# A change to a kernel

A Trainium2 kernel in raw Bass. Each change is traced through the code before it is run; then its result is given, and at the end why.

## The inputs

From the reference program:

~~~python
kernel_name = 'mk_gnn_ffn_d1_gnn_r8_e6b54f'
_drawn_inputs = setup_inputs
def setup_inputs(seed: int=0):
    np.random.seed(seed)
    _w = jnp.asarray
    def _rec_inputs():
        import jax
        import jax.numpy as jnp
        _gk = jax.random.key(seed)
        x = -0.0006008 + 1.001 * jax.random.normal(jax.random.fold_in(_gk, 1), (6250, 256), jnp.float32)
        src = jax.random.randint(jax.random.fold_in(_gk, 2), (100000,), 0, 6250, jnp.int32)
        dst = jax.random.randint(jax.random.fold_in(_gk, 3), (100000,), 0, 6250, jnp.int32)
        _o = jnp.argsort(dst, stable=True)
        src = src[_o]
        dst = dst[_o]
        return (x, src, dst)
    x, src, dst = _rec_inputs()
    def _L0_gnn_setup():
        import jax, jax.numpy as jnp
        import numpy as np
        N_NODES = 1250
        N_EDGES = 40000
        D_IN = 256
        D_OUT = 256
        key = jax.random.key(seed)
        k1, k2, k3, k4 = jax.random.split(key, 4)
        x = jax.random.normal(k1, (N_NODES, D_IN), dtype=jnp.float32)
        edge_index = jax.random.randint(k2, (2, N_EDGES), 0, N_NODES, dtype=jnp.int64)
        weight = jax.random.normal(k3, (2 * D_IN, D_OUT), dtype=jnp.float32) / np.sqrt(2 * D_IN)
        bias = jax.random.normal(k4, (D_OUT,), dtype=jnp.float32)
        return {'x': x, 'edge_index': edge_index, 'weight': weight, 'bias': bias}
    _L0_gnn_all = _L0_gnn_setup()
    _L0_gnn_in = {k: v for k, v in _L0_gnn_all.items() if k in ('weight', 'bias')}
    del _L0_gnn_all
    def _L0_ffn_setup():
        import math
        import jax, jax.numpy as jnp
        import numpy as np
        CAPACITY_FACTOR = 1.25
        key = jax.random.key(seed)
        ks = jax.random.split(key, 5)
        B, L, D, F, E = (8, 1024, 256, 1024, 8)
        h = jax.random.normal(ks[0], (B, L, D), dtype=jnp.float32)
        gate_w = jax.random.normal(ks[1], (D, E), dtype=jnp.float32) * 0.02
        gate_b = jnp.zeros((E,), dtype=jnp.float32)
        w1 = jax.random.normal(ks[2], (E, D, F), dtype=jnp.float32) * (1.0 / math.sqrt(D))
        b1 = jnp.zeros((E, F), dtype=jnp.float32)
        w2 = jax.random.normal(ks[3], (E, F, D), dtype=jnp.float32) * (1.0 / math.sqrt(F))
        b2 = jnp.zeros((E, D), dtype=jnp.float32)
        return {'h': h, 'gate_w': gate_w, 'gate_b': gate_b, 'w1': w1, 'b1': b1, 'w2': w2, 'b2': b2}
    _L0_ffn_all = _L0_ffn_setup()
    _L0_ffn_in = {k: v for k, v in _L0_ffn_all.items() if k in ('gate_w', 'gate_b', 'w1', 'b1', 'w2', 'b2')}
    del _L0_ffn_all
    return {'x': x, 'src': src, 'dst': dst, 'L0_gnn_weight': _L0_gnn_in['weight'], 'L0_gnn_bias': _L0_gnn_in['bias'], 'L0_ffn_gate_w': _L0_ffn_in['gate_w'], 'L0_ffn_gate_b': _L0_ffn_in['gate_b'], 'L0_ffn_w1': _L0_ffn_in['w1'], 'L0_ffn_b1': _L0_ffn_in['b1'], 'L0_ffn_w2': _L0_ffn_in['w2'], 'L0_ffn_b2': _L0_ffn_in['b2']}
def setup_inputs(seed=0):
    import zlib
    import numpy as np
    out = dict(_drawn_inputs(seed))
    spreads = {'L0_ffn_gate_b': (0.0, 0.1), 'L0_ffn_b1': (0.0, 0.8), 'L0_ffn_b2': (0.0, 0.8)}
    factors = {}
    for name, (base, spread) in spreads.items():
        noise = np.random.default_rng([zlib.crc32(name.encode()), seed]).standard_normal(out[name].shape)
        drawn = base * np.exp(spread * noise) if base else spread * noise
        out[name] = jnp.asarray(drawn.astype(out[name].dtype))
    for name, factor in factors.items():
        out[name] = (out[name] * factor).astype(out[name].dtype)
    return out
~~~

## The kernel

This version passes the check below. Parts that the changes do not touch are left out, as marked.

~~~python
import numpy as np
import concourse.bass as bass
from concourse import mybir
from contextlib import ExitStack
FP32 = mybir.dt.float32
BF16 = mybir.dt.bfloat16
I32 = mybir.dt.int32
I16 = mybir.dt.int16
ALU = mybir.AluOpType
ACT = mybir.ActivationFunctionType
AX = mybir.AxisListType.X
P = 128
N = 6250
D = 256
E_EDGES = 100000
NB = -(-N // P)
LAST = N - (NB - 1) * P
TQ = 4
QE = TQ * P
QH = 98
NQ = 2 * QH
QS = 4
# ... lines 23 to 28 stand in the diff
ROWSA = (FULLQ - QH) // 16 * 16
NG = NB // XG
EX = 8
# ... lines 32 to 36 left out
SLOTS = CH * P
ROW = 260
C_OFF, C_RSTD, C_GATE, C_NODE = D, D + 1, D + 2, D + 3
EPS = 1e-5
AW = D + 1
TRIPS = NQ // QS
C0 = EX + 1
TABW = 2 * TRIPS + 6
# ... lines 45 to 53 left out
def gnn_moe_layer(nc, x, src, dst, gnn_w, gnn_b, gate_w, gate_b, w1, b1, w2, b2, out):
    ds = bass.ds
    xn_d = nc.dram_tensor("xn_d", (N, D), FP32, kind="Internal").ap()
# ... lines 57 to 59 left out
    with ctx:
        def sb(name, shape, dt):
            return ctx.enter_context(nc.sbuf_tensor(name, shape, dt))
        def pb(name, shape):
            return ctx.enter_context(nc.psum_tensor(name, shape, FP32))
        def sem(name):
            return ctx.enter_context(nc.semaphore(name))
        w1_sb = sb("w1_sb", [P, KD, EX * F], FP32)
# ... lines 68 to 75 stand in the diff
        tri = sb("tri", [P, P], BF16)
        ones = sb("ones", [P, P], BF16)
        lane = sb("lane", [P, P], BF16)
        block0 = sb("block0", [P, NB], FP32)
        node_id = sb("node_id", [P, NB], FP32)
# ... lines 81 to 84 left out
        off1 = sb("off1", [P, NB], FP32)
        rstd1 = sb("rstd1", [P, NB], FP32)
        gw_sb = sb("gw_sb", [P, 2 * KD, D], FP32)
        gb_sb = sb("gb_sb", [P, D], FP32)
# ... lines 89 to 99 stand in the diff
        xb = sb("xb", [P, D], FP32)
        cat = sb("cat", [P, 2 * D], FP32)
        cat_t = sb("cat_t", [P, 2 * KD, P], FP32)
        row = sb("row", [P, ROW], FP32)
        slot = sb("slot", [P, 1], I32)
# ... lines 105 to 116 left out
        sent = sb("sent", [P, ROW], FP32)
        xl = sb("xl", [P, D], FP32)
        w1_flat = w1_sb[:, :, :].rearrange("p k f -> p (k f)")
        w2_flat = w2_sb[:, :, :].rearrange("p j f -> p (j f)")
        def carve(flat, at, n):
            return flat[:, at:at + n]
        XW = XG * D
        xin = [carve(w1_flat, g * XW, XW) for g in range(NG)]
        at = NG * XW
# ... lines 126 to 130 left out
        at = 0
        dst_i = carve(w2_flat, at, 2 * QE).bitcast(I32)
        src_i = carve(w2_flat, at + 2 * QE, 2 * QE).bitcast(I32)
        dst_f = carve(w2_flat, at + 4 * QE, 2 * QE)
        src_f = carve(w2_flat, at + 6 * QE, 2 * QE)
# ... lines 136 to 144 stand in the diff
        ps_y = pb("ps_y", [P, 512])
        ps_h = pb("ps_h", [P, 512])
        ps_t = pb("ps_t", [P, JF, P])
# ... lines 148 to 152 left out
        pool_step = sem("pool_step")
        pool_turn = sem("pool_turn")
# ... lines 155 to 166 left out
        xn_out = sem("xn_out")
        stage_f = sem("stage_f")
        edges_t = sem("edges_t")
# ... lines 170 to 175 stand in the diff
        gathered = [sem(f"gathered{s}") for s in range(2 * TQ)]
# ... lines 177 to 183 stand in the diff
        xb_in = sem("xb_in")
        xb_free = sem("xb_free")
        cat_ready = sem("cat_ready")
# ... lines 187 to 229 left out
        def _(sp):
            def load_x(g):
                blocks = XG if g < NG - 1 else XG - 1
                pieces = ((0, 4), (4, XG)) if g == 0 else ((0, blocks),)
                for lo, hi in pieces:
                    sp.dma_start(xin[g][:, lo * D:hi * D].rearrange("p (b d) -> p b d", d=D),
                                 x[ds((g * XG + lo) * P, (hi - lo) * P), :].rearrange("(b p) d -> p b d", p=P)
                                 ).then_inc(xin_rest if lo else xin_in[g], 16)
# ... lines 238 to 241 left out
            def store_xn(g):
# ... lines 243 to 245 left out
                if g == NG - 1:
                    for lo, hi in ((0, LASTA), (LASTA, LAST)):
                        sp.dma_start(xn_d[(NB - 1) * P + lo:(NB - 1) * P + hi, :],
                                     xin[g][lo:hi, (XG - 1) * D:XG * D]).then_inc(xn_out, 16)
            load_x(0)
            sp.wait_ge(stage_clear, 2)
            for dram, staged in ((dst, dst_i), (src, src_i)):
                sp.dma_start(staged[0:QH, 0:QE],
                             dram[0:QH * QE].rearrange("(p e) -> p e", e=QE)).then_inc(stage_in, 16)
                sp.dma_start(staged[0:ROWSA, QE:2 * QE],
                             dram[QH * QE:(QH + ROWSA) * QE].rearrange("(p e) -> p e", e=QE)).then_inc(stage_in, 16)
# ... lines 257 to 286 left out
            last, end, t_reg = (sp.alloc_register(n) for n in ("last_node_slot", "chunk_end", "slot"))
# ... lines 288 to 306 left out
            def load_ys(u, kept=False):
                sp.load(code, ctab[0:1, ds(u, 1), :])
                first = sp.snap(code[0], min_val=0, max_val=EX * SLOTS)
# ... lines 310 to 326 left out
            def trip(t, node=True, chunk=True, known=None, rows=P, next_known=None, next_rows=P, next_node=True,
# ... lines 328 to 340 left out
                if chunk:
                    sp.wait_ge(xc_ready, u + 1)
                    sp.sem_inc(sp_turn, 1)
                    next_rows_in(t, u, prev)
                    load_ys(u)
            sp.wait_ge(qtab_ready, 2)
            sp.wait_ge(x1_out, 16)
            sp.sem_inc(sp_turn, 1)
# ... lines 349 to 351 left out
            with sp.Fori(0, EX - 1) as t:
                trip(t, chunk=False, weights=True)
                sp.wait_ge(disp_out, 16 * (t + 1))
                sp.sem_inc(sp_turn, 1)
# ... lines 356 to 360 left out
            with sp.Fori(0, PAIRS) as u:
# ... lines 362 to 366 left out
                sp.sem_inc(sp_turn, 1)
# ... lines 368 to 382 left out
            sp.sem_inc(sp_turn, 1)
# ... lines 384 to 389 left out
            sp.sem_inc(sp_turn, 1)
        @block.gpsimd
        def _(pool):
            pool.memset(xin[NG - 1][:, (XG - 1) * D:XG * D], 0.0).then_inc(stage_clear, 1)
            pool.wait_ge(stage_clear, 2)
            for dram, staged in ((dst, dst_i), (src, src_i)):
                pool.dma_start(staged[ROWSA:ROWSA + 1, QE:2 * QE],
                               dram[(QH + ROWSA) * QE:FULLQ * QE].rearrange("(p e) -> p e", p=1)).then_inc(tail_in, 16)
                pool.dma_start(staged[FULLQ - QH:FULLQ - QH + 1, QE:QE + TAIL],
                               dram[FULLQ * QE:E_EDGES].rearrange("(p e) -> p e", p=1)).then_inc(tail_in, 16)
# ... lines 400 to 405 left out
            pool.memset(ring[:, :, D:AW], 1.0).then_inc(pool_step, 1)
            pool.wait_ge(pool_step, 1)
# ... lines 408 to 417 left out
            pool.memset(sm[:, :], 0.0)
            pool.memset(row[:, :], 0.0)
# ... lines 420 to 425 stand in the diff
            pool.iota(rev[:, :], [[-1, EX]], base=EX, channel_multiplier=0, allow_small_or_imprecise_dtypes=True)
            pool.iota(rev9[:, :], [[-1, EX]], base=EX + RV, channel_multiplier=0,
                      allow_small_or_imprecise_dtypes=True)
            pool.iota(tabs[0][:, 0:2 * TABW], [[1, 2 * TABW]], base=0, channel_multiplier=0,
# ... lines 430 to 432 left out
            pool.tensor_copy(dst_f[0:QH, :], dst_i[0:QH, :])
            pool.tensor_copy(src_f[0:QH, :], src_i[0:QH, :]).then_inc(stage_f, 1)
            for view, dram in ((gb_sb[:, :], gnn_b.rearrange("(a n) -> a n", a=1).to_broadcast((P, D))),
                               (gateb_sb[:, :], gate_b.rearrange("(a n) -> a n", a=1).to_broadcast((P, EX))),
# ... lines 437 to 444 stand in the diff
                pool.wait_ge(ring_free, (t * QS + k) * TQ + j + 1)
                pool.sem_inc(pool_turn, 1)
                pool.indirect_dma_start(
                    ring[:, (k % 2) * TQ + j, 0:D], None, xn_d[:, :],
                    bass.IndirectOffsetOnAxis(ap=idx[:, k * TQ + j:k * TQ + j + 1], axis=0)
                ).then_inc(gathered[(k % 2) * TQ + j], 16)
            def dispatch(t, rows=P, fill=False):
                pool.wait_ge(x1_out, 16)
                if fill:
                    pool.sem_inc(pool_turn, 1)
                    pool.wait_ge(fill_out, 16 * (t + 1))
                    pool.sem_inc(pool_turn, 1)
                pool.wait_ge(row_ready, t + 1)
                pool.sem_inc(pool_turn, 1)
# ... lines 459 to 461 left out
            def results(t):
                pool.wait_ge(res_ready, late_slot(t) + 1)
                pool.sem_inc(pool_turn, 1)
# ... lines 465 to 472 left out
            def replay(r):
                s, use = r % NRB, r // NRB
                pool.wait_ge(replay_in[s], 16 * (use + 1))
                pool.sem_inc(pool_turn, 1)
# ... lines 477 to 484 left out
            def quad(t, k):
                for j in range(TQ):
                    gather(t, k, j)
# ... lines 488 to 506 left out
            pool.wait_ge(ring_free, 2 * TQ + NQ * TQ)
# ... lines 508 to 521 left out
            pool.sem_inc(pool_turn, 1)
# ... lines 523 to 531 left out
        def _(act):
# ... lines 533 to 538 left out
            def rstd_start(first, groups):
                lo, hi = first * XG, (first + groups) * XG
                act.wait_ge(var1_ready, first + groups)
# ... lines 542 to 548 stand in the diff
                                   ps[:, 0:TQ, 0:QH], ACT.Copy).then_inc(edges_copied, 1)
            act.wait_ge(edges_t, 5)
            act.activation(b1_t[:, :], ps_a[:, 0, 0:EX * JF], ACT.Copy).then_inc(edges_copied, 1)
            for g in range(NG):
                act.wait_ge(rstd_ready, g // 2 + 1)
                for b in range(XA):
                    c = g * XG + b
                    last = act.activation(xin[g][:, b * D:(b + 1) * D], xin[g][:, b * D:(b + 1) * D], ACT.Identity,
                                          scale=rstd1[:, c:c + 1], bias=off1[:, c:c + 1])
                last.then_inc(xn_act, 1)
                if g % 2 and g + 1 < NG:
                    rstd_start(g + 1, min(2, NG - g - 1))
# ... lines 561 to 566 stand in the diff
            code = [act.alloc_register(n) for n in ("chunk_row", "chunk_expert")]
            last, end, t_reg = (act.alloc_register(n) for n in ("last_node_slot", "chunk_end", "slot"))
            def prepare_node(t, known=None):
                if known is None:
                    act.load([blk], ntab[0:1, ds(t, 1)])
# ... lines 572 to 576 left out
                act.activation(cat[:, D:2 * D], acc[:, ds(known * AW, D)], ACT.Identity, scale=sm[:, 21:22]
                               ).then_inc(cat_ready, 1)
            def late_trip(t, node=True, prev=True, next_node=True, next_known=None):
                u = late_slot(t)
                c = u + 1
                if prev:
                    act.wait_ge(xl_ps, t + 1)
                    act.activation(cat_t[:, 0:KD, :], ps_a[:, 0:KD, :], ACT.Copy).then_inc(xlt_ready, 1)
                    exponent(t)
                    out_bias(c)
                if node:
                    act.wait_ge(cat_ps, t + 1)
                    act.activation(cat_t[:, :, :], ps_a[:, :, :], ACT.Copy).then_inc(catt_ready, 1)
# ... lines 590 to 593 left out
                act.activation(xc_t, ps_t[:, 0:KD, :], ACT.Copy).then_inc(xct_ready, 1)
# ... lines 595 to 613 left out
            def exponent(t):
# ... lines 615 to 619 left out
                act.activation(sent[:, :], row[:, :], ACT.Copy).then_inc(exp_ready, 1)
# ... lines 621 to 634 left out
            def hidden(c, h, ps=ps_h):
                act.wait_ge(hid_ps, 2 * c - 1 + h)
                act.activation(hid[:, h * 512:(h + 1) * 512], ps[:, :], ACT.Copy).then_inc(hid_ready, 1)
# ... lines 638 to 650 left out
            def trip(t, up=None, next_known=None):
                act.wait_ge(xl_ps, t + 1)
                act.activation(cat_t[:, 0:KD, :], ps_a[:, 0:KD, :], ACT.Copy).then_inc(xlt_ready, 1)
# ... lines 654 to 660 left out
                act.activation(cat_t[:, :, :], ps_a[:, :, :], ACT.Copy).then_inc(catt_ready, 1)
                if up is not None:
                    act.wait_ge(xc_ps, c)
                    act.activation(xc_t, ps_t[:, 0:KD, :], ACT.Copy).then_inc(xct_ready, 1)
# ... lines 665 to 667 left out
                act.wait_ge(ring_free, (t * QS + 2) * TQ + 2 * TQ)
# ... lines 669 to 698 left out
            with act.While(lambda: act.snap(t_reg) < act.snap(end)):
                late_trip(act.snap(t_reg, min_val=TRIPS, max_val=NSLOTS - 1), node=False, prev=False)
                act.reg_add(t_reg, t_reg, 1)
            out_bias(act.snap(t_reg) - LATE + 1)
        @block.tensor
        def _(pe):
# ... lines 705 to 717 stand in the diff
                    last.then_inc(edges_t, 1)
            pe.wait_ge(b1_in, 16)
# ... lines 720 to 766 stand in the diff
                c = u + 1
                def load_expert():
# ... lines 769 to 776 stand in the diff
                        last_ = pe.transpose(ps_a[:, k, :], cat[:, k * P:(k + 1) * P], ident[:, :])
                    last_.then_inc(cat_ps, 1)
# ... lines 779 to 783 left out
                def linear(h):
# ... lines 785 to 791 left out
                def up(h):
# ... lines 793 to 796 left out
                    to = ps_q[0] if h and not quads else ps_h
# ... lines 798 to 822 left out
                def gate():
# ... lines 824 to 833 left out
                def steps(*parts_):
                    def run():
                        for on, f, *args in parts_:
# ... lines 837 to 855 stand in the diff
                if quads:
                    for k in range(QS):
                        quad(t, k, plan[k])
                else:
                    steps((prev, gate), (node, cat_transposes), (chunk, load_expert), (node, linear, 0),
# ... lines 861 to 867 stand in the diff
            with pe.Fori(0, PAIRS) as u:
                trip(u * 2 + C0, u, up_half=True)
                trip(u * 2 + (C0 + 1), u, down_half=True)
            pe.load([last], ends[0:1, 0:1])
# ... lines 872 to 878 left out
            pe.load([end], ends[0:1, 1:2])
            with pe.While(lambda: pe.snap(t_reg) < pe.snap(end)):
                trip(pe.snap(t_reg, min_val=TRIPS, max_val=NSLOTS - 1), quads=False, node=False, prev=False)
# ... lines 882 to 891 stand in the diff
                dve.tensor_reduce(qmm[0:QH, 0:2], rows, AX, ALU.min)
                dve.tensor_reduce(qmm[0:QH, 2:4], rows, AX, ALU.max)
                dve.drain()
# ... lines 895 to 909 stand in the diff
                dve.drain()
                dve.tensor_reduce(ta[:, 0:TRIPS], ps_b[0:1, 0:NQ].rearrange("o (u k) -> o u k", k=QS), AX, ALU.min)
# ... lines 912 to 942 left out
                dve.tensor_copy(ends[:, 0:1], last_f[:, :]).then_inc(qtab_ready, 1)
# ... lines 944 to 950 left out
            def stats(g):
# ... lines 952 to 960 left out
                for b in range(XG):
                    last = dve.bn_aggr(mv1[:, o + 2 * b:o + 2 * b + 2], bn1[:, b * 6:(b + 1) * 6])
                last.then_inc(var1_ready, 1)
                dve.drain()
            def rstds(first, groups):
                lo, hi = first * XG, (first + groups) * XG
                var, mean, r, tmp = mv1[:, 2 * lo + 1:2 * hi:2], mv1[:, 2 * lo:2 * hi:2], nt1[:, lo:hi], ln1[:, lo:hi]
                dve.wait_ge(ln1_ready, first // 2 + 1)
# ... lines 969 to 976 left out
                dve.scalar_tensor_tensor(out=off1[:, lo:hi], in0=mean, scalar=-1.0, in1=rstd1[:, lo:hi],
                                         op0=ALU.mult, op1=ALU.mult).then_inc(rstd_ready, 1)
# ... lines 979 to 985 left out
            dve.memset(src_i[ROWSA:QH, QE:2 * QE], 0).then_inc(stage_clear, 1)
# ... lines 987 to 990 left out
            rstds(0, 2)
            for g in range(NG):
# ... lines 993 to 1050 stand in the diff
                    return dve.snap(blk, min_val=0, max_val=NB - 2)
                return known
            def prepare_node(t, known=None):
# ... lines 1054 to 1059 left out
            def chains(*steps):
                steps = [list(c) for c in steps if c]
# ... lines 1062 to 1069 left out
            def finish_row(t):
# ... lines 1071 to 1085 left out
                def s4():
                    dve.tensor_tensor(slot[:, :], sm[:, 23:24], sm[:, 24:25], ALU.add).then_inc(row_ready, 1)
                return [s0, s1, s2, s3, s4]
            def new_row(t, known):
                def s0():
# ... lines 1091 to 1093 left out
                    dve.scalar_tensor_tensor(out=row[:, 0:D], in0=ps_a[:, 0:KD, :].rearrange("p k d -> p (k d)"),
                                             scalar=sm[:, 6:7], in1=xb[:, :],
                                             op0=ALU.mult, op1=ALU.add).then_inc(xb_free, 1)
                    dve.tensor_copy(row[:, C_NODE:C_NODE + 1], node_id[:, ds(known, 1)])
                def s1():
                    dve.tensor_tensor(row[:, 0:D], row[:, 0:D], gb_sb[:, :], ALU.add).then_inc(x1_ready, 1)
# ... lines 1100 to 1119 left out
            def route(t):
# ... lines 1121 to 1124 left out
                def s1():
                    dve.tensor_reduce(sm[:, 16:17], g8[:, 0, :], AX, ALU.min).then_inc(logit_ready, 1)
# ... lines 1127 to 1131 left out
                def s4():
                    dve.tensor_scalar(hot[:, :], rev9[:, :], sm[:, 25:26], valid[:, ds(t, 1)],
                                      ALU.is_equal, ALU.mult).then_inc(hot_ready, 1)
                    dve.tensor_scalar(sm[:, 19:20], sm[:, 25:26], valid[:, ds(t, 1)], None, ALU.mult)
                return [s0, s1, s2, s3, s4]
            def choose(u, whole=True):
                least = float(P) if whole else 1.0
                have, cand, hit, take, full = (g8[0:1, r, :] for r in (4, 5, 4, 7, 7))
# ... lines 1140 to 1166 left out
                def s8():
                    dve.sem_inc(code_ready, 1)
                return [s0] + ([top_up] if whole else []) + [s1, s2, s3, s4, s5, s6, s7, s8]
            def result(u, t=None):
                c = u + 1
                y, keep, lim = b2_b, cat[:, 0:D], cat[:, D:2 * D]
                def s0():
# ... lines 1174 to 1177 left out
                    dve.scalar_tensor_tensor(out=y[:, :], in0=ps_y[:, 0:D], scalar=ys[:, C_GATE:C_GATE + 1],
                                             in1=b2_b[:, :], op0=ALU.mult, op1=ALU.add).then_inc(y_read, 1)
# ... lines 1180 to 1191 left out
                def s7():
                    dve.sem_inc(res_ready, 1)
# ... lines 1194 to 1206 left out
            def late_trip(t, known=None, node=True, prev=True, next_node=True, next_known=None):
# ... lines 1208 to 1211 left out
                chains(result(u, t if node else None), finish_row(t) if prev else [])
                chains(new_row(t, known) if node else [])
                if node:
                    dve.drain()
# ... lines 1216 to 1226 stand in the diff
                trip(t, pick=-1)
            with dve.Fori(0, PAIRS) as u:
# ... lines 1229 to 1236 stand in the diff
            with dve.While(lambda: dve.snap(t_reg) + 1 < dve.snap(last)):
                late_trip(dve.snap(t_reg, min_val=TRIPS, max_val=TABW - 4))
                dve.reg_add(t_reg, t_reg, 1)
            late_trip(dve.snap(t_reg, min_val=TRIPS, max_val=TABW - 4), next_known=NB - 1)
# ... lines 1241 to 1284 left out
~~~

## The check

Each version is built for the chip and then run in the instruction-level simulator with its race detector on. The run must end, and the outputs must be finite and agree with the reference within bounds. A version can fail by a data race, a semaphore race, a deadlock, NaN or inf, wrong values, a read of memory that it has not written, or a refusal by the build. The simulator fills memory that was never written with NaN and refuses most reads of bytes that still belong to an earlier tile.

## Change 1, to the kernel above

~~~diff
--- before.py
+++ after.py
@@ -23,6 +23,8 @@
 FULLQ = E_EDGES // QE
 TAIL = E_EDGES - FULLQ * QE
 PAD_DST = 16383
+GN = 32
+GB = P // GN
 XG = 7
 XA = 6
 LASTA = LAST // 16 * 16
@@ -68,8 +70,8 @@
         w2_sb = sb("w2_sb", [P, JF, EX * D], FP32)
         acc = sb("acc", [P, NB * AW], FP32)
         ring = sb("ring", [P, 2 * TQ, AW], FP32)
-        dst_t = sb("dst_t", [P, NQ + 3, TQ], I16)
-        src_t = sb("src_t", [P, NQ + 3, TQ], I16)
+        dst_t = sb("dst_t", [P, NQ + 1, TQ], I16)
+        src_t = sb("src_t", [P, NQ + 2, TQ], I16)
         idx = sb("idx", [P, QS * TQ], I32)
         sel = sb("sel", [P, 2, TQ, P], FP32)
         ident = sb("ident", [P, P], FP32)
@@ -89,11 +91,12 @@
         gatew_sb = sb("gatew_sb", [P, KD, EX], FP32)
         gateb_sb = sb("gateb_sb", [P, EX], FP32)
         b1_t = sb("b1_t", [P, EX * JF], FP32)
-        qtab = sb("qtab", [1, NQ + QS, 2], I16)
+        qtab = sb("qtab", [1, NQ + 1, 2], I16)
+        mask = sb("mask", [P, 2, GB], FP32)
         ntab = sb("ntab", [1, TABW], I16)
         valid = sb("valid", [P, TABW], FP32)
         ctab = sb("ctab", [1, NSLOTS, 2], I16)
-        ends = sb("ends", [1, 2], I16)
+        ends = sb("ends", [1, 3], I16)
         last_f = sb("last_f", [1, 1], FP32)
         seen = sb("seen", [P, EX], FP32)
         taken = sb("taken", [1, EX], FP32)
@@ -136,9 +139,17 @@
         at -= 2 * QE
         qmm = carve(w2_flat, at + 10 * QE, 4)
         qmi = carve(w2_flat, at + 10 * QE + 8, 4).bitcast(I32)
-        qmf = carve(w2_flat, at + 10 * QE + 16, 4)
-        tabs = [carve(w2_flat, at + 10 * QE + 32 + i * 2 * TABW, 2 * TABW)[0:1, :] for i in range(4)]
-        one_row = carve(w2_flat, at + 10 * QE + 32 + 8 * TABW, P)[0:1, :]
+        qmf = carve(w2_flat, at + 10 * QE + 16, 6)
+        qgi = carve(w2_flat, at + 10 * QE + 24, 4).bitcast(I32)
+        qsi = carve(w2_flat, at + 10 * QE + 28, 2).bitcast(I32)
+        qvi = carve(w2_flat, at + 10 * QE + 30, 2).bitcast(I32)
+        qlo = carve(w2_flat, at + 10 * QE + 32, 2)
+        qb = carve(w2_flat, at + 10 * QE + 34, 4)
+        qfirst = carve(w2_flat, at + 10 * QE + 38, 2)
+        qsf = carve(w2_flat, at + 10 * QE + 40, 2)
+        vmax = carve(w2_flat, at + 10 * QE + 42, 1)[0:1, :]
+        tabs = [carve(w2_flat, at + 10 * QE + 48 + i * 2 * TABW, 2 * TABW)[0:1, :] for i in range(4)]
+        one_row = carve(w2_flat, at + 10 * QE + 48 + 8 * TABW, P)[0:1, :]
         ps_q = [pb(f"ps_q{i}", [P, 512]) for i in range(2)]
         ps_a = pb("ps_a", [P, 4, P])
         ps_b = pb("ps_b", [P, 512])
@@ -170,6 +181,13 @@
         edges_copied = sem("edges_copied")
         qblocks = sem("qblocks")
         qrow = sem("qrow")
+        qbase = sem("qbase")
+        dst_folded = sem("dst_folded")
+        extra_idx = sem("extra_idx")
+        extra_in = sem("extra_in")
+        extra_sel = sem("extra_sel")
+        extra_visit = sem("extra_visit")
+        extra_added = sem("extra_added")
         qtab_ready = sem("qtab_ready")
         weights_in = sem("weights_in")
         idx_ready = sem("idx_ready")
@@ -177,7 +195,6 @@
         ring_free = sem("ring_free")
         sel_ready = sem("sel_ready")
         visit_done = sem("visit_done")
-        acc_done = sem("acc_done")
         vrow = sem("vrow")
         valid_ps = sem("valid_ps")
         valid_ready = sem("valid_ready")
@@ -420,6 +437,11 @@
             pool.memset(hid[:, 0:C_NODE], 0.0)
             pool.memset(hid[:, C_NODE:C_NODE + 1], float(FAR)).then_inc(filler, 1)
             pool.memset(xb[:, :], 0.0)
+            pool.memset(mask[:, 0, :], 1.0)
+            pool.memset(mask[:, 1, :], 0.0)
+            for g in range(1, GB):
+                pool.memset(mask[0:g * GN, 0, g:g + 1], 0.0)
+                pool.memset(mask[0:g * GN, 1, g:g + 1], 1.0)
             pool.iota(lane[:, :], [[1, P]], base=0, channel_multiplier=0, allow_small_or_imprecise_dtypes=True)
             pool.iota(block0[:, :], [[P, NB]], base=0, channel_multiplier=0, allow_small_or_imprecise_dtypes=True)
             pool.iota(node_id[:, :], [[P, NB]], base=0, channel_multiplier=1, allow_small_or_imprecise_dtypes=True)
@@ -437,8 +459,35 @@
                                (gw_sb[:, :, :], gnn_w.rearrange("(k p) n -> p k n", p=P)),
                                (gatew_sb[:, :, :], gate_w.rearrange("(k p) n -> p k n", p=P))):
                 pool.dma_start(view, dram).then_inc(const_in, 16)
+            pool.wait_ge(qbase, 1)
+            for h in range(2):
+                low = dst_i.bitcast(FP32)[0:QH, h * QE:(h + 1) * QE]
+                full = dst_f[0:QH, h * QE:(h + 1) * QE]
+                pool.tensor_scalar(low, dst_i[0:QH, h * QE:(h + 1) * QE], qlo[0:QH, h:h + 1], float(-P),
+                                   ALU.is_lt, ALU.mult)
+                pool.tensor_scalar(full, full, qfirst[0:QH, h:h + 1], None, ALU.subtract)
+                pool.drain()
+                pool.tensor_tensor(full, full, low, ALU.add).then_inc(dst_folded, 1)
             pool.wait_ge(xn_out, 16 * (NG + 2))
             last, end, t_reg = (pool.alloc_register(n) for n in ("last_node_slot", "chunk_end", "slot"))
+            def extra_windows():
+                v, v_end, i = (pool.alloc_register(m) for m in ("window", "window_end", "extra"))
+                pool.wait_ge(qtab_ready, 1)
+                pool.sem_inc(pool_turn, 1)
+                pool.load([v_end], ends[0:1, 2:3])
+                pool.reg_mov(v, 1)
+                pool.reg_mov(i, 1)
+                with pool.While(lambda: pool.snap(v) < pool.snap(v_end)):
+                    with pool.Fori(0, NQ) as q:
+                        pool.wait_ge(extra_idx, pool.snap(i))
+                        pool.sem_inc(pool_turn, 1)
+                        for j in range(TQ):
+                            pool.indirect_dma_start(
+                                ring[:, j, 0:D], None, xn_d[:, :],
+                                bass.IndirectOffsetOnAxis(ap=idx[:, j:j + 1], axis=0)).then_inc(extra_in, 16)
+                        pool.reg_add(i, i, 1)
+                    pool.reg_add(v, v, 1)
+            extra_windows()
             def gather(t, k, j):
                 if j == 0 and k % 2 == 0:
                     pool.wait_ge(idx_ready, t * 2 + (k // 2 + 1))
@@ -542,7 +591,7 @@
                 rsqrt_start(nt1[:, lo:hi], mv1[:, 2 * lo + 1:2 * hi:2], ln1[:, lo:hi], eps_t[:, :]
                             ).then_inc(ln1_ready, 1)
             rstd_start(0, 2)
-            for m, to in enumerate((dst_t, src_t)):
+            for m, to in enumerate((src_t, dst_t)):
                 for h, ps in enumerate((ps_a, ps_t)):
                     act.wait_ge(edges_t, 2 * m + h + 1)
                     act.activation(to[:, h * QH:(h + 1) * QH, :].rearrange("p q j -> p j q"),
@@ -561,6 +610,21 @@
             def gather_rows(t, half):
                 act.activation(idx[:, half * 2 * TQ:(half + 1) * 2 * TQ].rearrange("p (q j) -> p q j", j=TQ),
                                src_t[:, ds(t * QS + half * 2, 2), :], ACT.Copy).then_inc(idx_ready, 1)
+            def extra_windows():
+                v, v_end, i = (act.alloc_register(m) for m in ("window", "window_end", "extra"))
+                act.wait_ge(qtab_ready, 1)
+                act.load([v_end], ends[0:1, 2:3])
+                act.reg_mov(v, 1)
+                act.reg_mov(i, 1)
+                with act.While(lambda: act.snap(v) < act.snap(v_end)):
+                    with act.Fori(0, NQ) as q:
+                        act.wait_ge(extra_added, act.snap(i))
+                        act.activation(idx[:, 0:TQ].rearrange("p (q j) -> p q j", j=TQ), src_t[:, ds(q, 1), :], ACT.Copy
+                                       ).then_inc(extra_idx, 1)
+                        act.reg_add(i, i, 1)
+                    act.reg_add(v, v, 1)
+                act.wait_ge(extra_added, act.snap(i))
+            extra_windows()
             gather_rows(0, 0)
             act.wait_ge(valid_ready, 1)
             blk = act.alloc_register("node_block")
@@ -705,13 +769,14 @@
             pe.sem_inc(ring_free, 2 * TQ)
             pe.sem_inc(xl_ps, 1)
             pe.sem_inc(y_ready, 1)
-            pe.sem_inc(visit_done, 2)
+            pe.sem_inc(visit_done, 1)
             pe.wait_ge(consts, 1)
             pe.wait_ge(stage_f, 1)
-            for m, staged in enumerate((dst_f, src_f)):
+            for m, staged in enumerate((src_f, dst_f)):
                 for h, ps in enumerate((ps_a, ps_t)):
                     if m:
                         pe.wait_ge(edges_copied, h + 1)
+                        pe.wait_ge(dst_folded, h + 1)
                     for j in range(TQ):
                         last = pe.transpose(ps[:, j, 0:QH], staged[0:QH, h * QE + j * P:h * QE + (j + 1) * P],
                                             ident[0:QH, 0:QH])
@@ -720,47 +785,46 @@
             pe.wait_ge(edges_copied, 3)
             pe.transpose(ps_a[:, 0, 0:EX * JF], b1_r, ident[0:EX * JF, 0:EX * JF]).then_inc(edges_t, 1)
             pe.wait_ge(qblocks, 1)
-            for m in range(4):
-                last = pe.matmul(ps_b[0:1, m * QH:(m + 1) * QH], qmf[0:QH, m:m + 1], ident[0:QH, 0:QH],
+            for m in range(6):
+                to = ps_b[0:1, m * QH:(m + 1) * QH] if m < 4 else ps_h[0:1, (m - 4) * QH:(m - 3) * QH]
+                last = pe.matmul(to, qmf[0:QH, m:m + 1], ident[0:QH, 0:QH],
                                  start=True, stop=True)
             last.then_inc(qrow, 1)
             pe.wait_ge(vrow, 1)
             pe.matmul(ps_b[:, 0:TABW], one_row[:, 0:P], tabs[3][:, 0:TABW], start=True, stop=True
                       ).then_inc(valid_ps, 1)
-            n = pe.alloc_register("visits")
-            b = pe.alloc_register("visit_block")
-            pe.reg_mov(n, 0)
-            ends_of = [pe.alloc_register("first_block"), pe.alloc_register("last_block")]
             code = [pe.alloc_register(m) for m in ("chunk_row", "chunk_expert")]
             last, end, t_reg = (pe.alloc_register(m) for m in ("last_node_slot", "chunk_end", "slot"))
             pe.wait_ge(qtab_ready, 2)
-            def visit(t, k, s, final, between=()):
-                ps = ps_q[s]
+            def extra_windows():
+                v, v_end, i = (pe.alloc_register(m) for m in ("window", "window_end", "extra"))
+                pe.load([v_end], ends[0:1, 2:3])
+                pe.reg_mov(v, 1)
+                pe.reg_mov(i, 1)
+                with pe.While(lambda: pe.snap(v) < pe.snap(v_end)):
+                    with pe.Fori(0, NQ) as q:
+                        pe.wait_ge(extra_sel, pe.snap(i))
+                        pe.wait_ge(extra_in, 16 * TQ * pe.snap(i))
+                        for j in range(TQ):
+                            mm = pe.matmul(ps_q[0][:, 0:AW], sel[:, 0, j, :], ring[:, j, 0:AW],
+                                           start=(j == 0), stop=(j == TQ - 1))
+                        mm.then_inc(extra_visit, 1)
+                        pe.reg_add(i, i, 1)
+                    pe.reg_add(v, v, 1)
+            extra_windows()
+            def quad(t, k, between):
+                ps = ps_q[k % 2]
+                pe.wait_ge(sel_ready, t * QS + k + 1)
                 for j in range(TQ):
                     pe.wait_ge(gathered[(k % 2) * TQ + j], 16 * (2 * t + k // 2 + 1))
-                    mm = pe.matmul(ps[:, 0:AW], sel[:, s, j, :], ring[:, (k % 2) * TQ + j, 0:AW],
+                    mm = pe.matmul(ps[:, 0:AW], sel[:, k % 2, j, :], ring[:, (k % 2) * TQ + j, 0:AW],
                                    start=(j == 0), stop=(j == TQ - 1), skip_group_check=True)
-                    if final:
-                        mm.then_inc(ring_free, 1)
+                    mm.then_inc(ring_free, 1)
                     if j == TQ - 1:
-                        if final:
-                            mm = pe.matmul(ps[:, AW + 1:AW + 2], ones[:, :], ones[:, 0:1], start=True, stop=True,
-                                           skip_group_check=True)
-                        mm.then_inc(visit_done, 1)
+                        pe.matmul(ps[:, AW + 1:AW + 2], ones[:, :], ones[:, 0:1], start=True, stop=True,
+                                  skip_group_check=True).then_inc(visit_done, 1)
                     if j < len(between):
                         between[j]()
-            def quad(t, k, between):
-                pe.reg_mov(b, ends_of[0])
-                with pe.While(lambda: pe.snap(b) < pe.snap(ends_of[1])):
-                    pe.wait_ge(sel_ready, pe.snap(n) + 2)
-                    pe.wait_ge(acc_done, pe.snap(n) + 2)
-                    visit(t, k, (k + 1) % 2, False)
-                    pe.reg_add(n, n, 1)
-                    pe.reg_add(b, b, 1)
-                pe.wait_ge(sel_ready, pe.snap(n) + 1)
-                pe.wait_ge(acc_done, pe.snap(n) + 1)
-                visit(t, k, k % 2, True, between)
-                pe.reg_add(n, n, 1)
             def trip(t, u=None, quads=True, node=True, prev=True, up_half=False, down_half=False, rows=P):
                 chunk = not quads
                 u = late_slot(t) if u is None else u
@@ -769,8 +833,6 @@
                     pe.load(code, ctab[0:1, ds(u, 1), :])
                 def expert():
                     return pe.snap(code[1], min_val=0, max_val=EX - 1)
-                def load_quad(k):
-                    pe.load(ends_of, qtab[0:1, ds(t * QS + k, 1), :])
                 def cat_transposes():
                     pe.wait_ge(cat_ready, t + 1)
                     for k in range(2 * KD):
@@ -837,19 +899,19 @@
                             if on:
                                 f(*args)
                     return run
-                plan = [[steps((prev, gate), (up_half, load_expert), (quads, load_quad, 1)),
+                plan = [[steps((prev, gate), (up_half, load_expert)),
                          steps((node, cat_transposes)),
                          steps((up_half, xc_transposes)),
                          steps((node, linear, 0))],
-                        [steps((node, linear, 1), (quads, load_quad, 2)),
+                        [steps((node, linear, 1)),
                          steps((prev, counts)),
                          steps(),
                          steps((up_half, up, 0), (down_half, down, (0, 1, 2, 3)))],
-                        [steps((quads, load_quad, 3)),
+                        [steps(),
                          steps(),
                          steps((up_half, hid_transposes, 0)),
                          steps((up_half, up, 1), (down_half, down, (4, 5, 6, 7)))],
-                        [steps((quads, load_quad, 4)),
+                        [steps(),
                          steps((up_half, hid_transposes, 1)),
                          steps(),
                          steps((node, xl_transposes))]]
@@ -861,7 +923,6 @@
                           (node, linear, 1), (prev, counts), (chunk, xc_transposes), (chunk, up, 0), (chunk, up, 1),
                           (chunk, hid_transposes, 0), (chunk, hid_transposes, 1), (chunk, down, (0, 1, 2, 3)),
                           (node, xl_transposes), (chunk, down, (4, 5, 6, 7)))()
-            pe.load(ends_of, qtab[0:1, 0:1, :])
             with pe.Fori(0, C0) as t:
                 trip(t)
             pe.wait_ge(weights_in, 16 * EX * (KD + JF // 4))
@@ -882,10 +943,10 @@
                 pe.reg_add(t_reg, t_reg, 1)
         @block.vector
         def _(dve):
-            dve.sem_inc(acc_done, 1)
+            dve.sem_inc(extra_added, 1)
             def edge_lists():
-                dve.memset(src_t[:, NQ:NQ + 3, :], 0)
-                dve.memset(dst_t[:, NQ:NQ + 3, :], PAD_DST)
+                dve.memset(src_t[:, NQ:NQ + 2, :], 0)
+                dve.memset(dst_t[:, NQ:NQ + 1, :], PAD_DST)
                 dve.memset(ps_q[1][:, 0:AW], 0.0)
                 dve.wait_ge(stage_f, 1)
                 rows = dst_f[0:QH, :].rearrange("p (h e) -> p h e", h=2)
@@ -895,15 +956,35 @@
                 dve.tensor_scalar(qmm[0:QH, :], qmm[0:QH, :], float(N - 1), None, ALU.min)
                 dve.drain()
                 dve.tensor_copy(qmi[0:QH, :], qmm[0:QH, :])
-                dve.drain()
-                dve.tensor_scalar(qmi[0:QH, :], qmi[0:QH, :], 7, None, ALU.logical_shift_right)
-                dve.drain()
-                dve.tensor_copy(qmf[0:QH, :], qmi[0:QH, :]).then_inc(qblocks, 1)
+                dve.tensor_scalar(dst_i[0:QH, :], dst_i[0:QH, :], P - 1, None, ALU.bitwise_and)
+                dve.drain()
+                dve.tensor_scalar(qgi[0:QH, :], qmi[0:QH, :], 7, None, ALU.logical_shift_right)
+                dve.tensor_scalar(qsi[0:QH, :], qmi[0:QH, 0:2], P - GN, None, ALU.bitwise_and)
+                dve.drain()
+                dve.tensor_scalar(qfirst[0:QH, :], qgi[0:QH, 0:2], float(P), None, ALU.mult)
+                dve.tensor_copy(qlo[0:QH, :], qsi[0:QH, :])
+                dve.drain().then_inc(qbase, 1)
+            def quad_windows():
+                dve.tensor_copy(qb[0:QH, :], qgi[0:QH, :])
+                dve.tensor_tensor(qsf[0:QH, :], qfirst[0:QH, :], qlo[0:QH, :], ALU.add)
+                dve.drain()
+                dve.tensor_copy(qmf[0:QH, 0:2], qb[0:QH, 0:2])
+                dve.tensor_tensor(qmf[0:QH, 2:4], qb[0:QH, 2:4], qb[0:QH, 0:2], ALU.is_gt)
+                dve.tensor_tensor(qvi[0:QH, :], qmm[0:QH, 2:4], qsf[0:QH, :], ALU.subtract)
+                dve.drain()
+                dve.tensor_scalar(qvi[0:QH, :], qvi[0:QH, :], 7, None, ALU.logical_shift_right)
+                dve.scalar_tensor_tensor(out=qmf[0:QH, 2:4], in0=qlo[0:QH, :], scalar=1.0 / GN, in1=qmf[0:QH, 2:4],
+                                         op0=ALU.mult, op1=ALU.mult)
+                dve.drain()
+                dve.tensor_copy(qmf[0:QH, 4:6], qvi[0:QH, :]).then_inc(qblocks, 1)
             def quad_table():
                 dve.wait_ge(qrow, 1)
-                dve.memset(qtab[0:1, NQ:NQ + QS, :], 0)
+                dve.memset(qtab[0:1, NQ:NQ + 1, :], 0)
+                dve.tensor_reduce(vmax, ps_h[0:1, 0:NQ], AX, ALU.max)
                 dve.tensor_copy(qtab[0:1, 0:NQ, :].rearrange("o q m -> o m q"),
-                                ps_b[0:1, 0:4 * QH].rearrange("o (m q) -> o m q", m=2)).then_inc(qtab_ready, 1)
+                                ps_b[0:1, 0:4 * QH].rearrange("o (m q) -> o m q", m=2))
+                dve.drain()
+                dve.tensor_scalar(ends[:, 2:3], vmax, 1.0, None, ALU.add).then_inc(qtab_ready, 1)
             def slot_tables():
                 count, ta, tb, tc = tabs
                 dve.memset(ta[:, :], float(NB))
@@ -993,58 +1074,72 @@
                 normal(g)
                 if g + 2 < NG:
                     stats(g + 2)
+                if g == 1:
+                    quad_windows()
                 if g % 2 and g + 1 < NG:
                     rstds(g + 1, min(2, NG - g - 1))
-                if g == 0:
+                if g == 3:
                     quad_table()
             dve.drain()
             dve.wait_ge(consts, 1)
             dve.wait_ge(edges_copied, 5)
-            def select(q, s, b):
-                dve.scalar_tensor_tensor(
+            def selection(q, s, window):
+                return dve.scalar_tensor_tensor(
                     out=sel[:, s, :, :], in0=lane[:, :].rearrange("p (j m) -> p j m", j=1).to_broadcast((P, TQ, P)),
-                    scalar=block0[:, ds(b, 1)],
+                    scalar=block0[:, ds(window, 1)],
                     in1=dst_t[:, ds(q, 1), :].rearrange("p q j -> p (q j)").rearrange("p (j m) -> p j m", m=1)
                     .to_broadcast((P, TQ, P)),
-                    op0=ALU.add, op1=ALU.is_equal).then_inc(sel_ready, 1)
-            def add(s, b):
+                    op0=ALU.add, op1=ALU.is_equal)
+            def add_part(s, part, b, first):
                 to = acc[:, ds(b * AW, AW)]
-                dve.tensor_tensor(to, to, ps_q[s][:, 0:AW], ALU.add).then_inc(acc_done, 1)
-            n = dve.alloc_register("visits")
-            b = dve.alloc_register("visit_block")
-            pending = dve.alloc_register("pending_block")
-            ends_of = [[dve.alloc_register(f"first_block{i}"), dve.alloc_register(f"last_block{i}")] for i in range(2)]
-            dve.reg_mov(n, 0)
-            dve.reg_mov(pending, 0)
+                dve.scalar_tensor_tensor(out=to, in0=ps_q[s][:, 0:AW], scalar=mask[:, part, ds(first, 1)], in1=to,
+                                         op0=ALU.mult, op1=ALU.add)
             slot_tables()
             dve.drain()
+            pending = [[dve.alloc_register(f"first_block{i}"), dve.alloc_register(f"first_group{i}")] for i in range(2)]
             blk = dve.alloc_register("node_block")
             last, end, t_reg = (dve.alloc_register(m) for m in ("last_node_slot", "chunk_end", "slot"))
+            def extra_windows():
+                v, v_end, i, b = (dve.alloc_register(m) for m in ("window", "window_end", "extra", "window_block"))
+                first, group = pending[0]
+                dve.load([v_end], ends[0:1, 2:3])
+                dve.reg_mov(v, 1)
+                dve.reg_mov(i, 1)
+                with dve.While(lambda: dve.snap(v) < dve.snap(v_end)):
+                    with dve.Fori(0, NQ) as q:
+                        dve.load(pending[0], qtab[0:1, ds(q, 1), :])
+                        window = dve.snap(v, min_val=0, max_val=NB - 1)
+                        visits = dve.snap(i)
+                        selection(q, 0, window).then_inc(extra_sel, 1)
+                        dve.wait_ge(extra_visit, visits)
+                        dve.drain()
+                        for part in range(2):
+                            dve.reg_add(b, first, v)
+                            dve.reg_add(b, b, part)
+                            with dve.While(lambda: dve.snap(b) < NB):
+                                add_part(0, part, dve.snap(b, min_val=0, max_val=NB - 1),
+                                         dve.snap(group, min_val=0, max_val=GB - 1))
+                                dve.reg_add(b, b, NB)
+                        dve.drain().then_inc(extra_added, 1)
+                        dve.reg_add(i, i, 1)
+                    dve.reg_add(v, v, 1)
+            def add(s):
+                first, group = pending[s]
+                b = dve.snap(first, min_val=0, max_val=NB - 1)
+                add_part(s, 0, b, dve.snap(group, min_val=0, max_val=GB - 1))
+                with dve.While(lambda: dve.snap(group) > 0):
+                    add_part(s, 1, dve.snap(dve.snap(first) + 1, min_val=0, max_val=NB - 1),
+                             dve.snap(group, min_val=0, max_val=GB - 1))
+                    dve.reg_mov(group, 0)
             def turn(t, k):
-                lo, hi = ends_of[k % 2]
-                dve.reg_mov(b, lo)
-                with dve.While(lambda: dve.snap(b) < dve.snap(hi)):
-                    to = dve.snap(b, min_val=0, max_val=NB - 1)
-                    q = dve.snap(t * QS + k, min_val=0, max_val=NQ)
-                    dve.drain()
-                    if k == 0:
-                        dve.wait_ge(cat_ready, t + 1)
-                    dve.wait_ge(visit_done, dve.snap(n) + 2)
-                    select(q, (k + 1) % 2, to)
-                    add((k + 1) % 2, dve.snap(pending, min_val=0, max_val=NB - 1))
-                    dve.reg_mov(pending, b)
-                    dve.reg_add(n, n, 1)
-                    dve.reg_add(b, b, 1)
+                s = (k + 1) % 2
                 dve.drain()
                 if k == 0:
                     dve.wait_ge(cat_ready, t + 1)
-                dve.wait_ge(visit_done, dve.snap(n) + 2)
-                select(dve.snap(t * QS + k + 1, min_val=0, max_val=NQ), (k + 1) % 2,
-                       dve.snap(ends_of[(k + 1) % 2][1], min_val=0, max_val=NB - 1))
-                add((k + 1) % 2, dve.snap(pending, min_val=0, max_val=NB - 1))
-                dve.reg_mov(pending, b)
-                dve.reg_add(n, n, 1)
-                dve.load(ends_of[k % 2], qtab[0:1, ds(t * QS + k + 2, 1), :])
+                dve.wait_ge(visit_done, t * QS + k + 1)
+                add(s)
+                selection(dve.snap(t * QS + k + 1, min_val=0, max_val=NQ), s, 0).then_inc(sel_ready, 1)
+                dve.load(pending[s], qtab[0:1, ds(t * QS + k + 1, 1), :])
             def block_of(t, known):
                 if known is None:
                     dve.load([blk], ntab[0:1, ds(t, 1)])
@@ -1216,11 +1311,13 @@
                     chains(normalise_row(t))
                     if next_node:
                         chains(prepare_node(t + 1, next_known))
+            extra_windows()
             dve.wait_ge(const_in, 16 * 4)
             chains(prepare_node(0))
-            for i in range(2):
-                dve.load(ends_of[i], qtab[0:1, i:i + 1, :])
-            select(dve.snap(n), 0, dve.snap(ends_of[0][1], min_val=0, max_val=NB - 1))
+            dve.reg_mov(pending[1][0], 0)
+            dve.reg_mov(pending[1][1], 0)
+            dve.load(pending[0], qtab[0:1, 0:1, :])
+            selection(0, 0, 0).then_inc(sel_ready, 1)
             with dve.Fori(0, EX) as t:
                 trip(t)
             with dve.Fori(EX, C0) as t:
@@ -1229,8 +1326,8 @@
                 trip(u * 2 + C0, take=u)
                 trip(u * 2 + (C0 + 1), pick=u)
             dve.drain()
-            dve.wait_ge(visit_done, dve.snap(n) + 2)
-            add((NQ - 1) % 2, dve.snap(pending, min_val=0, max_val=NB - 1))
+            dve.wait_ge(visit_done, NQ + 1)
+            add((NQ - 1) % 2)
             dve.drain()
             dve.load([last], ends[0:1, 0:1])
             dve.reg_mov(t_reg, TRIPS)
~~~

### Trace

1. Hunks in order.
 - New GN=32, GB=4. `dst_t` shrinks to NQ+1 = 197 quads, `src_t` to NQ+2 = 198, `qtab` to 197 rows. New `mask` [P,2,4]; `ends` gets a third column.
 - Scratch in `w2_flat`: `qgi`, `qsi`, `qvi`, `qlo`, `qb`, `qfirst`, `qsf`, `vmax`; `tabs` moves by 16.
 - Semaphores: `qbase`, `dst_folded` and five `extra_*` added, `acc_done` removed.
 - Pool: mask memsets, a fold of `dst_f`, `extra_windows`.
 - Act: src copied before dst, `extra_windows`.
 - PE: src first, six table matmuls (two into `ps_h`), one visit per quad.
 - DVE: window base, `quad_windows`, `quad_table` at g == 3, masked adds, new `turn`.

2. Scratch layout beyond `at + 10*QE`: qmm 0-3, qmi 8-11, qmf 16-21, qgi 24-27, qsi 28-29, qvi 30-31, qlo 32-33, qb 34-37, qfirst 38-39, qsf 40-41, vmax 42, tabs from 48. No two overlap. TABW = 104, so the area ends at 48+832+128 = 1008 past that base, far inside 16384 columns. SBUF itself changes only slightly.

3. Is the fold arithmetic right? Let s = 128*b0 + lo, lo = min & 96. The Pool forms dst - 128*b0, minus 128 where (dst & 127) < lo. Example: min 1000, b0 = 7, dst&127 = 104, lo = 96. A dst of 1010 gives 114; a dst of 1030 gives 134-128 = 6. `selection` with window 0 puts them on lanes 114 and 6. `mask[:,0,3]` keeps lanes 96-127 for block 7, `mask[:,1,3]` keeps 0-95 for block 8. Correct. If both ends are in one block, `is_gt` gives group 0 and a mask of ones, and no lane below lo is selected.

4. The padding: 16383 & 127 = 127, never below lo; folded it is at least 16383-6144 = 10239, above every lane of every window and inside I16. The tail quad's maximum is clamped to 6249, so b_last is 48. The extra row NQ holds 16383 and selects nothing.

5. Is the fold ordered? DVE reduces `dst_f` after `stage_f`, masks `dst_i`, drains, and signals `dve.drain().then_inc(qbase, 1)`. Only then does the Pool rewrite `dst_i` and `dst_f`, with a Pool drain before the add. The original `dst_i` readers precede `stage_f`. PE waits `dst_folded` h+1 before the dst transposes, and `edges_copied` h+1 frees each bank.

6. Could the startup deadlock? PE src transposes need only `stage_f`; dst needs `qbase`, which waits for nothing later. Act copies all five, then PE reaches `qblocks`, signalled at g == 1. DVE `rstds(0, 2)` needs Act's `rstd_start(0, 2)`, issued before Act's edge waits. `quad_table` at g == 3 waits on `qrow`, needing edges, b1 and `qblocks`, all earlier. No cycle is found.

7. Table matmuls: four 98-wide slices take ps_b columns 0-391, two take ps_h 0-195. All six `qmf` columns are written. DVE reads ps_h before `qtab_ready` 1, and PE waits for 2 before its later use. `ends[:,2:3]` is written after a drain and carries the increment; Act and Pool wait for 1. The later writes of `ends` concern other columns.

8. Do extra windows run? Edges are sorted, 100000 over 6250 nodes: 16 per node, so a 512-edge quad spans about 32 nodes. max - s is then about 32+31, under 128; vmax = 0 and v_end = 1. Every `While` from v = 1 is skipped. Act's closing wait asks `extra_added` >= 1, met by DVE's opening increment. The bodies have consistent thresholds too: `extra_in` waits 64*i for four full DMAs.

9. Steady state by hand. `sel_ready` is 1 after `selection(0, 0, 0)`; quad 0 waits 1. turn(0,0): s = 1, `visit_done` 1 from PE's opening increment, adds the zeroed ps_q[1] to block 0, selects quad 1, loads pending[1] = qtab[1]. turn(0,1): waits 2, adds ps_q[0] with pending[0] = qtab[0], selects quad 2. Middle, t = 20, k = 2: waits 83, quad 81 done, s = 1, right. Last: turn(48,3) waits 196, selects row 196 and loads qtab[196]; the final add waits 197 = 1+196.

10. Does removing `acc_done` open a PSUM hazard? Quad 2 overwrites ps_q[0] after `sel_ready` 3, carried by the selection issued after the add of quad 0. The Trainium skill's PSUM page calls the Vector queue strict FIFO, and its DVE page has the next op wait for the pipe to empty, so the read precedes. During turn k the PE writes the other bank. Late use of ps_q[0] has quad 195's wait covering adds through 193, the same reach as `acc_done` had, with the chunk chain after it.

11. Second part: acc[b0] and acc[b0+1] are different columns; the next turn starts with a drain. `dve.snap(first) + 1` executes only when group > 0, hence b_last > b0 and the index is at most 48. Operands: in0 in PSUM, in1 and the [P,1] scalar in SBUF, starting at partition 0; one PSUM input only.

12. Mask: memsets start at partition 0 with 32, 64, 96 rows. The overlapping Pool writes hit the same core's partitions in that core's order. DVE reads after `stage_f`, alongside `lane` and `block0`, written after the mask on the same queue; the increment is on Pool's later `tensor_copy` to `src_f`.

13. Is a node block ever read before its adds? Formerly a quad's lower blocks were added within its own turn and only the last block stayed pending; now the whole of quad 4t-1 is pending when node t is prepared. The table's reading of `ta` is left out. A table safe for the old pending last block at a boundary must already keep one trip's margin; one that was not so careful would now give wrong sums. `cat_ready` before turn(t,0)'s add keeps that access from being a race. This stays a residual doubt.

14. Weighing: no certain fault is found. The riskiest new access is the reuse of ps_q after the masked add, closed by `selection(...).then_inc(sel_ready, 1)` behind it. The forecast is a pass; the leading alternative is wrong values from the delayed lower-block add.

Verdict before the run: it passes the check (chance of passing: 77 in 100).

### Result

The version failed with a data race.

~~~text
RaceCondition: Single-core race (core 0)
WRITE(mask) without proper synchronization with prior op WRITE(mask) which is Pool instruction #31, but this WRITE is only synchronized with Pool instructions through #16.
Prior Instruction I-812 :  PL Memset out=[dt.float32@mask_set:[[8, 128], [1, 4]]] mode=Const constant=1065353216 
Current Instruction I-814 :  PL Memset out=[dt.float32@mask_set+1:[[8, 32], [1, 1]]] mode=Const constant=0 
~~~

## Trying a fix

The message names two Pool memsets of `mask`. I-812, Pool instruction #31, writes 1.0 over plane 0: 128 partitions, four columns. I-814 writes 0 from offset 1, one column on 32 partitions: `mask[0:g * GN, 0, g:g + 1]` at g = 1. The second rewrites bytes of the first, but is synchronized only through #16. No drain or wait stands between them, and queue order alone does not count. Step 12 saw the overlap and wrongly accepted it on a same-core argument. The change's mask loop set it off; all six of its memsets overlap the two full writes. The repair must order these writes or give each byte one writer. Disjoint writes need no semaphore count; the fold's overlapping operations already have `pool.drain()`.

~~~diff
--- before.py
+++ after.py
@@ -438,9 +438,10 @@
             pool.memset(hid[:, C_NODE:C_NODE + 1], float(FAR)).then_inc(filler, 1)
             pool.memset(xb[:, :], 0.0)
-            pool.memset(mask[:, 0, :], 1.0)
-            pool.memset(mask[:, 1, :], 0.0)
-            for g in range(1, GB):
-                pool.memset(mask[0:g * GN, 0, g:g + 1], 0.0)
-                pool.memset(mask[0:g * GN, 1, g:g + 1], 1.0)
+            for g in range(GB):
+                pool.memset(mask[g * GN:(g + 1) * GN, 0, 0:g + 1], 1.0)
+                pool.memset(mask[g * GN:(g + 1) * GN, 1, 0:g + 1], 0.0)
+                if g + 1 < GB:
+                    pool.memset(mask[g * GN:(g + 1) * GN, 0, g + 1:GB], 0.0)
+                    pool.memset(mask[g * GN:(g + 1) * GN, 1, g + 1:GB], 1.0)
             pool.iota(lane[:, :], [[1, P]], base=0, channel_multiplier=0, allow_small_or_imprecise_dtypes=True)
             pool.iota(block0[:, :], [[P, NB]], base=0, channel_multiplier=0, allow_small_or_imprecise_dtypes=True)
~~~

Each of the four bands of 32 partitions is split at column g + 1 in both planes, so all 14 writes are disjoint and cover the mask. Plane 0 is 1 exactly where the band index is at least the column; plane 1 is its complement, as before. Starts at 0, 32, 64 and 96 with 32 rows should build. No count moves. The remaining risk is a later fault that this early stop hid, chiefly the delayed adds or the fold. Chance of passing: 77 in 100.

The patched version failed with a data race.

~~~text
RaceCondition: Serialization hazard (Pool instruction with Q7 core 2 writing SBUF partitions 32-47 then Pool instruction with Q7 core 0 writing SBUF partitions 32-47): the earlier instruction is Pool instruction #30 and engine Pool is only synchronized with Pool instructions through #16 when the current instruction issues; two Q7 cores both reading, or both writing, the same 16 SBUF partitions at the same time can corrupt data and hang the Pool engine (seen on trn2 hardware). Make the Pool engine wait for the earlier instruction's completion before it issues the current one.
Earlier instruction:
I-811 :  PL Memset out=[dt.float32@xb_set:[[256, 128], [1, 256]]] mode=Const constant=0 
Current instruction:
I-816 :  PL Memset out=[dt.float32@mask_set+256:[[8, 32], [1, 2]]] mode=Const constant=1065353216 
~~~

### A second try, on top of the first

The overlap named first is gone; the first patch fell short by bringing a Pool hazard of its own. I-811, instruction #30, is `pool.memset(xb[:, :], 0.0)`: it starts at partition 0, so core 2 writes partitions 32-47. I-816 writes two mask columns starting at partition 32, the g = 1 band of plane 0. Pool cores are counted from the operand's start partition, so core 0 writes those same partitions, and Pool is synchronized only through #16. Every band from g = 1 on has this slip. Waits between Pool memsets could cure it, but VectorE is the only user of `mask` and has no such core split. Writing the disjoint bands there, in `edge_lists`, removes both Pool faults without a new semaphore.

~~~diff
--- before.py
+++ after.py
@@ -438,10 +438,4 @@
             pool.memset(hid[:, C_NODE:C_NODE + 1], float(FAR)).then_inc(filler, 1)
             pool.memset(xb[:, :], 0.0)
-            for g in range(GB):
-                pool.memset(mask[g * GN:(g + 1) * GN, 0, 0:g + 1], 1.0)
-                pool.memset(mask[g * GN:(g + 1) * GN, 1, 0:g + 1], 0.0)
-                if g + 1 < GB:
-                    pool.memset(mask[g * GN:(g + 1) * GN, 0, g + 1:GB], 0.0)
-                    pool.memset(mask[g * GN:(g + 1) * GN, 1, g + 1:GB], 1.0)
             pool.iota(lane[:, :], [[1, P]], base=0, channel_multiplier=0, allow_small_or_imprecise_dtypes=True)
             pool.iota(block0[:, :], [[P, NB]], base=0, channel_multiplier=0, allow_small_or_imprecise_dtypes=True)
@@ -947,4 +941,10 @@
             dve.sem_inc(extra_added, 1)
             def edge_lists():
+                for g in range(GB):
+                    dve.memset(mask[g * GN:(g + 1) * GN, 0, 0:g + 1], 1.0)
+                    dve.memset(mask[g * GN:(g + 1) * GN, 1, 0:g + 1], 0.0)
+                    if g + 1 < GB:
+                        dve.memset(mask[g * GN:(g + 1) * GN, 0, g + 1:GB], 0.0)
+                        dve.memset(mask[g * GN:(g + 1) * GN, 1, g + 1:GB], 1.0)
                 dve.memset(src_t[:, NQ:NQ + 2, :], 0)
                 dve.memset(dst_t[:, NQ:NQ + 1, :], PAD_DST)
~~~

Pool no longer touches `mask`. The 14 VectorE writes are disjoint, and the drains in `edge_lists` and before `selection` stand between them and the first masked add on the same engine. The starts are whole bands of 32 partitions, and no semaphore count changes. The remaining Pool operations of the change start at partition 0. What may still fail is a fault the early stops hid: the fold's order or the delayed add of a lower block. Chance of passing: 78 in 100.

The patched version passed the check.

The pass confirms that no other fault the check can see was hidden on the paths that ran; the patched version was not run on a chip. It cures the fault: each byte of `mask` has one writer, and VectorE drains before the masked adds. The call of `edge_lists` is left out, so its place rests on a guess. VectorE takes over the fill, as 14 memsets. The `extra_windows` loop bodies, skipped by step 8's count, stay untested.

## Why change 1 failed

The deciding rule comes from the first message: the checker does not take Pool program order as ordering two writes to the same bytes. The change's own fold follows that rule: `pool.drain()` stands before the `pool.tensor_tensor` that rewrites `full`, and the check accepted that pair. Before the change there was no `mask`, so nothing was rewritten here.

On a chip this pair looks harmless. Both operands start at partition 0, so each overlapping partition belongs to the same Q7 core in both, and the Trainium skill's TensorE page calls GPSIMD strict FIFO per Q7. Chip behaviour was not run.

The second run gives another rule. The core that serves a partition follows from the operand's start, so two unsynchronised Pool instructions with different starts can put two cores on the same 16 partitions, even in different tiles. Disjoint bytes do not help. That hazard is real on trn2. The change's own memsets all started at partition 0; the first patch brought it in.

The trace in hindsight. Step 12 went wrong. It found the exact overlap, then closed it with "The overlapping Pool writes hit the same core's partitions in that core's order." The core mapping is correct for these operands, but the step assumed that order on one core satisfies the race detector, and the check includes that detector.

The printed code gave the signal: the loop rewrites bytes of the two full memsets with neither a wait nor a drain between them.

Step 14 named the PSUM reuse as the riskiest access and passed over this pair. Step 6 misstated the waits of PE, without bearing on the fault: the src transposes also follow `pe.wait_ge(consts, 1)`, and PE reaches `pe.wait_ge(qblocks, 1)` after `pe.wait_ge(edges_copied, 3)`, not after all five copies. Step 10 leaned on the pipe emptying; the better ground was in-order execution, since the case is a Vector read of the bank, a later Vector write to `sel`, and only then the PE's overwrite. Step 13's doubt about a delayed block add was left open. The patched version keeps the change's `turn` and its outputs agree, so the delay gave no wrong values on these inputs.

To carry over. When new Pool memsets overwrite part of a tile that an earlier Pool memset filled, look for a completion increment and a wait, or an explicit drain, between them: matching Q7 cores may protect the chip, yet without one of these this race detector still rejects the pair. Splitting such writes by partition changes their start, and with it which core serves each partition, so disjoint Pool writes can still need a wait.
